# A change to a kernel

A Trainium2 kernel in raw Bass. Each change is traced through the code before it is run; then its result is given, and at the end why.

## The inputs

From the reference program:

~~~python
kernel_name = 'mk_flamingo_gated_d2_seqx_r8_3b70f5'
~~~

The reference program's inputs, by name, type and shape:

~~~text
x: float32 [32, 128, 128]
ctx_1024: float32 [32, 128, 128]
g_xattn: float32 [2]
g_ffn: float32 [2]
L0_xattn_ifgate_w: float32 [16, 384]
L0_xattn_ifgate_b: float32 [16]
L0_xattn_outnorm_w: float32 [128]
L0_ffn_W1: float32 [512, 128]
L0_ffn_b1: float32 [512]
L0_ffn_W2: float32 [128, 512]
L0_ffn_b2: float32 [128]
L1_ffn_gate_weight: float32 [8, 128]
L1_ffn_w1: float32 [8, 512, 128]
L1_ffn_b1: float32 [8, 512]
L1_ffn_w2: float32 [8, 128, 512]
L1_ffn_b2: float32 [8, 128]
~~~

## The kernel

This version passes the check below. Parts that the changes do not touch are left out, as marked.

~~~python
from contextlib import ExitStack
import concourse.bass as bass
import concourse.mybir as mybir
F32 = mybir.dt.float32
BF16 = mybir.dt.bfloat16
I32 = mybir.dt.int32
U32 = mybir.dt.uint32
ALU = mybir.AluOpType
ACT = mybir.ActivationFunctionType
AX = mybir.AxisListType.X
P = 128
B = 32
D = 128
NH, DH = 8, 16
HID = 512
NC = HID // P
E = 8
G4 = B // 4
TOK = B * P
KTH = 4 * 128 * 6
MAGIC = 12582912.0
BIG = 1e30
LN_EPS, NORM_EPS, BACKEND_EPS = 1e-5, 1e-6, 5e-5
GATE_CAP = 15.0
VW = DH + 1
RC = 32
CHUNKS = [(0, 32), (32, 32), (64, 32), (96, 16), (112, 16)]
NRC = len(CHUNKS)
R9 = 5 * 16
MIN, DIAG, LEFT, SCAN, CUT = range(5)
PLACE_0 = 7
BACK = [sum(5 * rows // 4 for _, rows in CHUNKS[:c]) for c in range(NRC)]
LEFT_DONE = [BACK[c] + 3 * CHUNKS[c][1] // 4 for c in range(NRC - 1)] + [BACK[-1] + 3]
CUT_DONE = [BACK[c] + 5 * CHUNKS[c][1] // 4 for c in range(NRC - 1)] + [BACK[-1] + 6 + CHUNKS[-1][1] // 4]
SHIFT = [31] + [29 - 2 * n for n in range(15)] + [0]
ROUNDS = len(SHIFT)
NS = 2
RW = P + 1
def program(nc, x, ctx_, g_x, g_f, if_w, if_b, on_w, a_w1, a_b1, a_w2, a_b2, gate_w, m_w1, m_b1, m_w2, m_b2, out):
    with ExitStack() as stack:
        def sb(name, shape, dt=F32):
            return stack.enter_context(nc.sbuf_tensor(name, shape, dt))
        def sem(name):
            return stack.enter_context(nc.semaphore(name))
        def dram(name, shape, dt):
            return nc.dram_tensor(name, shape, dt)
        xs = sb("xs", [P, B, D])
# ... lines 48 to 50 left out
        A = sb("A", [P, 16384])
        Bm = sb("Bm", [P, 14848])
        slab = sb("slab", [P, 2048])
        slab2 = sb("slab2", [P, 512])
        PS = stack.enter_context(nc.psum_tensor("PS", [P, 8, 512], F32))
        xn = xn_w1[:].rearrange("p (b d) -> p b d", b=B)
# ... lines 57 to 69 left out
        hid = A[:, 0:16384].rearrange("p (c t) -> p c t", c=NC)
        hq = Bm[:, 0:8192].bitcast(BF16).rearrange("p (c t) -> p c t", c=NC)
# ... lines 72 to 78 left out
        kb = A[:, 8192:16384].bitcast(BF16).rearrange("p (i j) -> p i j", i=P)
        rring = Bm[:, 0:2 * (RC + 1) * RW].rearrange("p (s r j) -> p s r j", s=2, r=RC + 1)
        o0 = 2 * (RC + 1) * RW
        r9 = Bm[:, o0:o0 + 9 * RW].rearrange("p (r j) -> p r j", r=9)
# ... lines 83 to 88 left out
        ch_d = Bm[:, o0:o0 + 512].bitcast(BF16).rearrange("p (r j) -> p r j", r=8)
        path = Bm[:, 0:4096].rearrange("p (b j) -> p b j", b=B)
# ... lines 91 to 105 left out
        iota2 = sb("iota2", [P, P])
# ... lines 107 to 116 left out
        bns = sb("bns", [P, B, 6])
# ... lines 118 to 140 left out
        qs = sb("qs", [P, 40])
# ... lines 142 to 148 left out
        ee = sb("ee", [B, P + 4])
        rowm = sb("rowm", [B, P])
        pathm = Bm[:, 4096:8192].rearrange("p (b j) -> p b j", b=B)
        hmm = sb("hmm", [P, 2, B])
        selw = A[:, 16000:16384].bitcast(BF16).rearrange("p (k n) -> p k n", k=3)
        eT = sb("eT", [P, 2, B])
        aa_tmp = Bm[:, 10752:14848].rearrange("p (b d) -> p b d", b=B)
        wraw = slab[:, 0:1024].rearrange("p (s c) -> p s c", s=2)
        wcp = slab[:, 1024:2048].rearrange("p (s c) -> p s c", s=2)
        lg = A[:, 15360:15616].rearrange("p (b e) -> p b e", b=B)
        gts = A[:, 15616:15872].rearrange("p (b e) -> p b e", b=B)
        gtT = A[0:32, 15872:16128].rearrange("p (s t) -> p s t", s=2)
        sel = sb("sel", [P, 16])
# ... lines 162 to 167 left out
        S = {n: sem(n) for n in (
# ... lines 169 to 171 left out
            "gates_summed", "gates_biased", "gates_capped", "nlf_ready", "cumsum_done", "a_ready", "a_turned",
            "m_ready", "m_turned", "m_tok_ready", "expnm_ready", "parts_ready", "mblk_ready", "vaug_ready",
            "kslot_ready", "qslot_ready", "ld_ready", "sc_ready", "exp_done", "prod_done", "av_done", "o_kept",
            "gain_ready", "norm_step", "onto_step", "osq_done", "osum_done", "osqrt_done", "x2_ready",
            "mm_ready", "mm_turned", "mm_global", "mm_spread", "scale_ready", "x_scaled", "xq_ready",
            "xq_turned", "xqT_kept", "aw_in", "w_scaled", "wq_ready", "wq_turned", "wq_kept",
            "ffn1_done", "gelu_done", "h_scaled", "hq_ready", "b2_added", "ffn2_done", "ffn2_added",
            "x3T_turned", "x3T_kept", "dsum_done", "dsq_ready", "dist_ready", "d_out", "row_done", "rowm_done",
            "r9_in", "back_done", "k_made", "k_in",
            "track_done", "e_turned", "e_kept", "path_ready", "expanded", "expanded_added",
            "raw_turned", "raw_kept", "w_split",
            "x4_turned", "x4_kept", "x4_split", "logits_done", "count_ready", "count_all", "gates_ready", "late_added", "bias_added", "gb_kept",
            "gt_turned", "gt_kept", "gb_done", "gb_added", "h_ready", "h_gelu", "h_high", "h_low_even", "h_low_odd", "y_ready",
            "y_added", "stored")}
        x_in = [sem(f"x_in{c}") for c in range(4)]
        ctx_in = [sem(f"ctx_in{c}") for c in range(4)]
        d_in = [sem(f"d_in{c}") for c in range(2)]
        raw_in = [sem(f"raw_in{c}") for c in range(2)]
        def bank(n, a=0, b=512):
            return PS[:, n, a:b]
        def bankb(n):
            return PS[:, n, 0:256].bitcast(BF16)
        def g4(ap, g):
            return ap[:, 4 * g:4 * g + 4]
        def four(ap):
            return ap.rearrange("p (k t) -> p k t", k=4)
        def rep(ap, n):
            return ap.unsqueeze(1).to_broadcast([ap.shape[0], n, ap.shape[1]])
        def heads(m):
            return oall[:, bass.ds(m * 4, 4), :].rearrange("p b (h w) -> p (b h) w", h=NH)
        def last(ap, n):
            return ap.unsqueeze(2).to_broadcast([ap.shape[0], ap.shape[1], n])
        def raw_load(pool, n):
            if n < E:
                dst, src = four(wraw[:, n % 2, :]), m_w1[n].rearrange("(c p) d -> p c d", c=NC)
            else:
                dst, src = wraw[:, n % 2, :], m_w2[n - E]
            pool.dma_start(dst, src).then_inc(raw_in[n % 2], 16)
        def steps_out(sp, c):
            first, rows = CHUNKS[c]
            h = rows // 4
            sp.wait_ge(S["back_done"], CUT_DONE[c])
            for q in range(4):
                sp.dma_start(kb[0:B, first + h * q:first + h * q + h], ch_d[32 * q:32 * q + 32, 0:h]).then_inc(S["k_in"], 16)
        def back(dve, c, stage, q0, q1):
            h = CHUNKS[c][1] // 4
            q = slice(q0, q1)
            end = c == NRC - 1
            def after(stage):
                dve.wait_ge(S["back_done"], BACK[c] + (stage if end else stage * h + q0) + 1)
            if stage == MIN:
                if q0 == 0:
                    dve.wait_ge(S["r9_in"], R9 * (c + 1))
                    if c >= 1:
                        dve.wait_ge(S["k_made"], c)
                ins = dve.tensor_tensor(ch_m[:, q], r9[:, q0:q1, 0:P], r9[:, q0:q1, 1:RW], ALU.min)
            elif stage == DIAG:
                ins = dve.tensor_tensor(ch_g[:, q], r9[:, q0:q1, 0:P], r9[:, q0:q1, 1:RW], ALU.is_le)
            elif stage == LEFT:
                after(MIN)
                ins = dve.tensor_tensor(ch_m[:, q], r9[:, q0 + 1:q1 + 1, 0:P], ch_m[:, q], ALU.is_ge)
            elif stage == SCAN:
                if not end:
                    dve.wait_ge(S["k_made"], c + 1)
                ks = ch_k[:, q].rearrange("p r j -> p (r j)")
                ins = dve.tensor_tensor_scan(ch_s[:, q, 1:RW].rearrange("p r j -> p (r j)"), ks, ks, 0.0, ALU.max, ALU.max)
            else:
                if end:
                    dve.wait_ge(S["back_done"], CUT_DONE[c] - 1)
                else:
                    after(SCAN)
                if c >= 1:
                    dve.wait_ge(S["k_in"], 64 * c)
                ins = dve.tensor_tensor(ch_d[:, q], ch_s[:, q, 1:RW], ch_s[:, q, 0:P], ALU.subtract)
            ins.then_inc(S["back_done"], 1)
        def back_part(dve, c, n):
            h = CHUNKS[c][1] // 4
            each = 1 if CHUNKS[c + 1][1] == RC else 2
            n -= PLACE_0
            first, wait = 3 * h // each, 3 * h // (1 + each)
            for k in range(each):
                if 0 <= n < first:
                    m = each * n + k
                elif first + wait <= n:
                    m = each * (n - wait) + k
                else:
# ... lines 258 to 262 left out
        def _(sp):
# ... lines 264 to 268 left out
            for c in range(4):
                sp.dma_start(xs[:, 8 * c:8 * c + 8], x[8 * c:8 * c + 8].rearrange("b t d -> t b d")).then_inc(x_in[c], 16)
                sp.dma_start(cs[:, 8 * c:8 * c + 8], ctx_[8 * c:8 * c + 8].rearrange("b t d -> t b d")).then_inc(ctx_in[c], 16)
                if c == 0:
                    for dst, src in small:
                        sp.dma_start(dst, src).then_inc(S["small_in"], 16)
            sp.wait_ge(S["consts_made"], 1)
            for k in range(4):
                sp.dma_start(b2blk[8 * k:8 * k + 8, k, :], m_b2).then_inc(S["b2_in"], 16)
            sp.wait_ge(S["q_turned"], G4)
            sp.dma_start(w1n.rearrange("p (c d) -> p c d", c=NC), a_w1.rearrange("(c p) d -> p c d", c=NC)).then_inc(S["aw_in"], 16)
            sp.dma_start(w2n, a_w2).then_inc(S["aw_in"], 16)
            for g in range(G4):
                sp.wait_ge(S["dist_ready"], g + 1)
                sp.dma_start(d_dram[4 * g:4 * g + 4].rearrange("b i j -> i b j"), g4(dist, g)).then_inc(S["d_out"], 16)
            sp.wait_ge(S["d_out"], 16 * G4)
            for c in range(2):
                sp.dma_start(dring[0:B, c], d_dram[:, RC * c:RC * c + RC]).then_inc(d_in[c], 16)
            for c, (first, rows) in enumerate(CHUNKS):
                if c >= 1:
                    sp.wait_ge(S["back_done"], LEFT_DONE[c - 1])
                sp.wait_ge(S["row_done"], first + rows)
                h = rows // 4
                above = rring[0:B, (c - 1) % 2, CHUNKS[c - 1][1]] if c else rring[0:B, 0, 0]
                sp.dma_start(r9[0:B, 0], above).then_inc(S["r9_in"], 16)
                for q in range(4):
                    lo = 0 if q else 1
                    sp.dma_start(r9[32 * q:32 * q + 32, lo:h + 1], rring[0:B, c % 2, h * q + lo:h * q + h + 1]).then_inc(S["r9_in"], 16)
                if c >= 1:
                    steps_out(sp, c - 1)
                if c < 2:
                    sp.dma_start(dring[0:B, c], d_dram[:, RC * (c + 2):RC * (c + 3)]).then_inc(d_in[c], 16)
            steps_out(sp, NRC - 1)
            for blk in range(2 * NS):
                sp.wait_ge(S["bias_added"], blk + 1)
                sp.dma_start(out[4 * blk:4 * blk + 4].rearrange("b t d -> t b d"), g4(xs, blk)).then_inc(S["stored"], 16)
            with sp.Fori(2 * NS, G4) as blk:
                sp.wait_ge(S["y_added"], blk * E + (E + 2))
                sp.dma_start(out[bass.ds(blk * 4, 4)].rearrange("b t d -> t b d"),
                             xs[:, bass.ds(blk * 4, 4)]).then_inc(S["stored"], 16)
            sp.wait_ge(S["stored"], 16 * G4)
        @block.gpsimd
        def _(pool):
            steps = [0]
            def link(ins):
                steps[0] += 1
                ins.then_inc(S["pool_step"], 1)
                pool.wait_ge(S["pool_step"], steps[0])
# ... lines 317 to 330 left out
            pool.affine_select(out=tri[:], in_=tri[:], compare_op=ALU.is_ge, fill=0.0, base=0, pattern=line, channel_multiplier=-1)
            pool.affine_select(out=neg[:], in_=neg[:], compare_op=ALU.is_ge, fill=-BIG, base=0, pattern=line, channel_multiplier=-1).then_inc(S["consts_made"], 1)
            for c in range(4):
                pool.wait_ge(ctx_in[c], 16)
# ... lines 335 to 339 left out
            def slot_keys(g, k):
                pool.wait_ge(S["sc_ready"], g * 8 + (2 * k + 2))
                pool.tensor_copy(kslot[:, k % 2, :], kT[:, bass.ds(g * 512 + k * P, P)]).then_inc(S["kslot_ready"], 1)
            def squares(m):
                pool.wait_ge(S["o_kept"], m * 8 + 10)
                o3 = heads(m)[:, :, 0:DH]
                pool.tensor_tensor(osq[:, bass.ds(m * 512, 512)].rearrange("p (m w) -> p m w", w=DH), o3, o3, ALU.mult).then_inc(S["osq_done"], 1)
            def chain(ins, m, i):
                ins.then_inc(S["onto_step"], 1)
                pool.wait_ge(S["onto_step"], m * 3 + i)
            def normed(m):
                pool.wait_ge(S["osum_done"], m + 1)
                t = osq[:, bass.ds(m * 512, 512)]
                f = fin[:, 1, bass.ds(m * 32, 32)]
                chain(pool.tensor_tensor(f, f, mhalf[:], ALU.pow), m, 1)
                chain(pool.tensor_tensor(t.rearrange("p (m w) -> p m w", w=DH), heads(m)[:, :, 0:DH], last(f, DH), ALU.mult), m, 2)
            def onto(m):
                t4 = four(osq[:, bass.ds(m * 512, 512)])
                chain(pool.tensor_tensor(t4, t4, rep(onw_b[:], 4), ALU.mult), m, 3)
                row = xs[:, bass.ds(m * 4, 4), :]
                pool.tensor_tensor(row, row, t4, ALU.add).then_inc(S["x2_ready"], 1)
# ... lines 361 to 368 left out
                slot_keys(g, 3)
                if g:
                    onto(g - 1)
            pool.wait_ge(S["scale_ready"], 2)
            pool.wait_ge(S["ln_done"], 2 * G4)
            pool.tensor_tensor(xs[:], xs[:], rep(ab2_b[:], B), ALU.add).then_inc(S["b2_added"], 1)
            raw_load(pool, 0)
            raw_load(pool, 1)
            pool.wait_ge(S["dsum_done"], G4)
            for n in range(2 * E):
                wh, wl = (w1h, w1l) if n < E else (w2h, w2l)
                pool.wait_ge(S["raw_kept"], n + 1)
                if n + 2 < 2 * E:
                    raw_load(pool, n + 2)
                src = four(wcp[:, n % 2, :])
                link(pool.tensor_scalar(wh[:, n % E], src, 1.0, 0.0, ALU.mult, ALU.add))
                pool.tensor_tensor(wl[:, n % E], src, wh[:, n % E], ALU.subtract).then_inc(S["w_split"], 1)
            pool.memset(ch_s[:, :, 0:1], 0.0)
            for c in range(NRC - 1):
# ... lines 388 to 391 left out
            for g in range(G4):
                pool.wait_ge(S["x4_kept"], g + 1)
                w = slice(512 * g, 512 * g + 512)
                pool.tensor_tensor(x4l[:, w], x4f[:, g % 2, :], x4h[:, w], ALU.subtract).then_inc(S["x4_split"], 1)
            def low(blk, e, c):
                pool.wait_ge(S["h_high"], blk * (E * NC) + (e * NC + c + 1))
                pool.tensor_tensor(hl[:, e % 2, c, :], hf[:, c, :], hh[:, e % 2, c, :], ALU.subtract)\
                    .then_inc(S["h_low_even" if c % 2 == 0 else "h_low_odd"], 1)
            with pool.Fori(0, NS) as blk:
                for e in range(E):
# ... lines 402 to 408 left out
        def _(act):
            steps = [0]
            def link(ins):
                steps[0] += 1
                ins.then_inc(S["act_step"], 1)
                act.wait_ge(S["act_step"], steps[0])
            def ln(n):
                for h in range(2):
                    act.wait_ge(S["bn_done"], 2 * n + h + 1)
                    act.activation(lnt[:, 5, 16 * h:16 * h + 16], lnt[:, 4, 16 * h:16 * h + 16], ACT.Sqrt, bias=cst[:, 0:1]).then_inc(S["ln_sqrt"], 1)
            act.sem_inc(S["exp_done"], 2)
            act.sem_inc(S["o_kept"], 2)
# ... lines 421 to 433 left out
            link(act.activation(nlf, pre[:, :, NH:2 * NH], ACT.Exp, scale=-GATE_CAP))
            act.activation(nlf, nlf, ACT.Ln, bias=cst[:, 3:4]).then_inc(S["nlf_ready"], 1)
            act.wait_ge(S["m_tok_ready"], 1)
            act.activation(expnm[:], expnm[:], ACT.Exp).then_inc(S["expnm_ready"], 1)
            act.wait_ge(S["scale_ready"], 1)
            act.activation(wtmp[:, 0:HID], w1n, ACT.Identity, scale=qs[:, 2:3], bias=cst[:, 2:3])
            act.activation(wtmp[:, HID:2 * HID], w2n, ACT.Identity, scale=qs[:, 3:4], bias=cst[:, 2:3]).then_inc(S["w_scaled"], 1)
            with act.Fori(0, G4) as g:
                def keep(m):
                    act.wait_ge(S["av_done"], g * 8 + (m + 3))
                    o = 2 * VW * (m % 2)
                    own = PS[:, 6 + m % 2, o:o + 4 * 7 * VW].rearrange("p (j w) -> p j w", j=4)[:, :, 0:VW]
                    act.activation(oall[:, bass.ds(g * 4 + m // 2, 1), 4 * VW * (m % 2):4 * VW * (m % 2) + 4 * VW]
                                   .rearrange("p b (j w) -> p (b j) w", j=4), own, ACT.Copy).then_inc(S["o_kept"], 1)
# ... lines 448 to 461 left out
            for c in range(4):
                act.wait_ge(S["ln_done"], G4 + 2 * c + 2)
                v = xn[:, 8 * c:8 * c + 8]
                act.activation(v, v, ACT.Identity, scale=qs[:, 8:9], bias=cst[:, 2:3]).then_inc(S["x_scaled"], 1)
            for n in range(2):
                act.wait_ge(S["wq_turned"], n + 1)
                dst = w1q if n == 0 else w2q.rearrange("p c d -> p (c d)")
                act.activation(dst, bankb(5 + n), ACT.Copy).then_inc(S["wq_kept"], 1)
            for nb in range(G4):
                act.wait_ge(S["xq_turned"], nb + 1)
                act.activation(xqT[:, 512 * nb:512 * nb + 512], bankb(nb % 2), ACT.Copy).then_inc(S["xqT_kept"], 1)
                for c in range(NC):
                    act.wait_ge(S["ffn1_done"], NC * nb + c + 1)
                    act.activation(hid[:, c, 512 * nb:512 * nb + 512], bank(2 + c), ACT.Gelu, scale=qs[:, 12:13],
                                   bias=small_t[:, 80 + c:81 + c]).then_inc(S["gelu_done"], 1)
            act.wait_ge(S["scale_ready"], 3)
            for nb in range(G4):
                v = hid[:, :, 512 * nb:512 * nb + 512]
                act.activation(v, v, ACT.Identity, scale=qs[:, 16:17], bias=cst[:, 2:3]).then_inc(S["h_scaled"], 1)
            ln(2)
            for g in range(G4 + 1):
# ... lines 483 to 490 left out
                    act.activation(g4(dist, g - 1), g4(dsq, g - 1), ACT.Sqrt).then_inc(S["dist_ready"], 1)
            for n in range(2 * E):
                if n >= 2:
                    act.wait_ge(S["w_split"], n - 1)
                act.wait_ge(S["raw_turned"], n + 1)
                act.activation(wcp[:, n % 2, :], bank(4 + n % 2), ACT.Copy).then_inc(S["raw_kept"], 1)
            ln(3)
            for g in range(G4):
                act.wait_ge(S["x4_turned"], g + 1)
                if g >= 2:
                    act.wait_ge(S["logits_done"], g - 1)
                    act.wait_ge(S["x4_split"], g - 1)
                act.activation(x4f[:, g % 2, :], bank(6 + g % 2), ACT.Copy)
                act.activation(x4h[:, 512 * g:512 * g + 512], bank(6 + g % 2), ACT.Copy).then_inc(S["x4_kept"], 1)
            def gelu(blk, e):
                for c in range(NC):
                    act.wait_ge(S["h_ready"], blk * (E * NC) + (e * NC + c + 1))
                    act.wait_ge(S["h_low_even" if c % 2 == 0 else "h_low_odd"], blk * (2 * E) + (2 * e + c // 2 + 1))
                    b1 = small_t[:, 48 + e * NC + c:49 + e * NC + c]
                    act.activation(hf[:, c, :], bank(c), ACT.Gelu_apprx_tanh, bias=b1).then_inc(S["h_gelu"], 1)
            def keep_y(blk, e):
                act.wait_ge(S["y_ready"], blk * E + (e + 3))
                act.activation(ykept[:, bass.ds(blk * (512 * E) + e * 512, 512)], bank(4 + e % 2), ACT.Copy).then_inc(S["y_added"], 1)
# ... lines 514 to 533 left out
        def _(dve):
            steps = [0]
            def link(ins):
                steps[0] += 1
                ins.then_inc(S["dve_step"], 1)
                dve.wait_ge(S["dve_step"], steps[0])
            def ts(out, a, s1, s2, op0, op1=ALU.bypass):
                return dve.tensor_scalar(out, a, s1, s2, op0, op1)
            def ln_stats(n, h):
                w = slice(16 * h, 16 * h + 16)
                t = lambda k: lnt[:, k, w]
                dve.tensor_tensor(t(0), bns[:, w, 1], bns[:, w, 4], ALU.add)
                dve.tensor_tensor(t(1), bns[:, w, 1], bns[:, w, 4], ALU.subtract)
                link(dve.tensor_tensor(t(2), bns[:, w, 2], bns[:, w, 5], ALU.add))
                ts(t(3), t(0), 0.5, None, ALU.mult)
                link(dve.tensor_tensor(t(6), t(1), t(1), ALU.mult))
                link(ts(t(6), t(6), 0.25, None, ALU.mult))
                dve.scalar_tensor_tensor(out=t(4), in0=t(2), scalar=1.0 / D, in1=t(6), op0=ALU.mult, op1=ALU.add).then_inc(S["bn_done"], 1)
            def ln_scales(n, h):
                w = slice(16 * h, 16 * h + 16)
                dve.wait_ge(S["ln_sqrt"], 2 * n + h + 1)
                link(dve.reciprocal(lnt[:, 7, w], lnt[:, 5, w]))
            def ln_apply(h, src, dst):
                for b in range(16 * h, 16 * h + 16):
                    ins = ts(dst[:, b, :], src[:, b, :], lnt[:, 3, b:b + 1], lnt[:, 7, b:b + 1], ALU.subtract, ALU.mult)
                    if b % 4 == 3:
                        ins.then_inc(S["ln_done"], 1)
            def ln(n, src, dst, src_ready=None):
                for h in range(2):
                    for b in range(16 * h, 16 * h + 16):
                        if src_ready is not None:
                            src_ready(b)
                        ins = dve.bn_stats(bns[:, b, :], src[:, b, :])
                    link(ins)
                    ln_stats(n, h)
                for h in range(2):
                    ln_scales(n, h)
                    ln_apply(h, src, dst)
            def spread(n):
                dve.wait_ge(S["mm_turned"], n + 1)
                link(dve.tensor_reduce(gq[0:2, 0:1], PS[0:2, 7, 0:P], AX, ALU.max))
                ts(gq[0:2, 2:4], identf[0:2, 0:2], gq[0:2, 0:1], None, ALU.mult).then_inc(S["mm_global"], 1)
                dve.wait_ge(S["mm_spread"], n + 1)
                link(dve.tensor_copy(mm[:, 2:4], bank(7, P, P + 2)))
            def affine(o):
                q = lambda k: qs[:, o + k:o + k + 1]
                link(dve.tensor_tensor(q(0), mm[:, 2:3], mm[:, 3:4], ALU.add))
                link(ts(q(1), q(0), 1.0 / 255.0, 1e-8, ALU.mult, ALU.max))
                link(dve.reciprocal(q(0), q(1)))
                link(ts(q(2), q(0), mm[:, 3:4], MAGIC, ALU.mult, ALU.add))
                link(ts(q(2), q(2), MAGIC, -128.0, ALU.subtract, ALU.add))
                link(ts(q(2), q(2), -128.0, 127.0, ALU.max, ALU.min))
                ts(q(3), q(2), -1.0, MAGIC + 127.0, ALU.mult, ALU.add)
                link(ts(q(2), q(2), -1.0, MAGIC - 128.0, ALU.mult, ALU.add))
# ... lines 588 to 615 left out
            def x_here(b):
                if b % 8 == 0:
                    dve.wait_ge(x_in[b // 8], 16)
# ... lines 619 to 665 left out
            def weights_of(g, k, half):
                u = g * 8 + (2 * k + half)
                dve.wait_ge(S["exp_done"], u + 3)
                dve.wait_ge(S["sc_ready"], u + 5)
                dve.wait_ge(S["av_done"], u + 1)
                dve.tensor_tensor(smat[:, half, :].rearrange("p (j c) -> p j c", j=2),
                                  decay[:, half, :].rearrange("p (j c) -> p j c", j=2),
                                  PS[:, 2 + 2 * half:4 + 2 * half, 0:256], ALU.mult).then_inc(S["prod_done"], 1)
            def slot_queries(g, k):
                dve.wait_ge(S["sc_ready"], g * 8 + (2 * k + 2))
                for r in range(2):
                    ins = ts(qslot[:, k % 2, r], qT[:, bass.ds(g * 512 + k * P, P)], pm[:, r:r + 1], None, ALU.mult)
                ins.then_inc(S["qslot_ready"], 1)
            def divisors(m):
                f = lambda k: fin[:, k, bass.ds(m * 32, 32)]
                dve.wait_ge(S["o_kept"], m * 8 + 10)
                s3 = heads(m)[:, :, DH:VW]
                chain(dve.scalar_tensor_tensor(out=f(0).unsqueeze(2), in0=s3, scalar=-1.0, in1=s3, op0=ALU.mult, op1=ALU.max), m, 1)
                chain(dve.scalar_tensor_tensor(out=f(0), in0=f(0), scalar=4 * BACKEND_EPS,
                                              in1=expnm[:].rearrange("p b h -> p (b h)")[:, bass.ds(m * 32, 32)],
                                              op0=ALU.add, op1=ALU.max), m, 2)
                dve.scalar_tensor_tensor(out=f(2), in0=f(0), scalar=NORM_EPS, in1=f(0), op0=ALU.mult, op1=ALU.mult)
            def mean_squares(m):
                f = lambda k: fin[:, k, bass.ds(m * 32, 32)]
                dve.wait_ge(S["osq_done"], m + 1)
                chain(dve.tensor_reduce(f(1), osq[:, bass.ds(m * 512, 512)].rearrange("p (m w) -> p m w", w=DH), AX, ALU.add), m, 3)
                dve.scalar_tensor_tensor(out=f(1), in0=f(1), scalar=1.0 / DH, in1=f(2), op0=ALU.mult, op1=ALU.add).then_inc(S["osum_done"], 1)
            def x_stats(m):
                dve.wait_ge(S["x2_ready"], m + 1)
                for k in range(4):
                    dve.bn_stats(bns[:].rearrange("p b s -> p (b s)")[:, bass.ds(m * 24 + 6 * k, 6)],
                                 xs[:].rearrange("p b d -> p (b d)")[:, bass.ds(m * 512 + P * k, P)])
            def x_range(m, w):
                op = ALU.max if w == 0 else ALU.min
                return dve.tensor_reduce(hmm[:, w, bass.ds(m * 4, 4)], xs[:, bass.ds(m * 4, 4), :], AX, op)
            def chain(ins, m, i):
                ins.then_inc(S["norm_step"], 1)
                dve.wait_ge(S["norm_step"], m * 3 + i)
# ... lines 704 to 756 left out
            link(dve.tensor_tensor(four(t), four(t), rep(onw_b[:], 4), ALU.mult))
            dve.tensor_tensor(g4(xs, m), g4(xs, m), four(t), ALU.add).then_inc(S["x2_ready"], 1)
            ln_stats(1, 0)
            x_stats(m)
# ... lines 761 to 767 left out
            link(ts(hmm[:, 1, :], hmm[:, 1, :], -1.0, None, ALU.mult))
            dve.tensor_reduce(mm[:, 0:2], hmm[:], AX, ALU.max).then_inc(S["mm_ready"], 1)
            ln_apply(0, xs, xn)
            spread(1)
# ... lines 772 to 778 left out
            for c in range(4):
                v = xn_w1[:, 1024 * c:1024 * c + 1024]
                dve.wait_ge(S["x_scaled"], c + 1)
                link(ts(v, v, qs[:, affine_x + 2:affine_x + 3], qs[:, affine_x + 3:affine_x + 4], ALU.max, ALU.min))
                ts(xq[:, 1024 * c:1024 * c + 1024], v, MAGIC, None, ALU.subtract).then_inc(S["xq_ready"], 1)
            for nb in range(G4):
                dve.wait_ge(S["gelu_done"], NC * (nb + 1))
                v = hid[:, :, 512 * nb:512 * nb + 512]
                dve.tensor_reduce(hmm[:, 0, NC * nb:NC * nb + NC], v, AX, ALU.max)
# ... lines 788 to 790 left out
            link(dve.tensor_reduce(mm[:, 4:5], hmm[:, 1, :], AX, ALU.min))
            ts(mm[:, 1:2], mm[:, 4:5], -1.0, None, ALU.mult).then_inc(S["mm_ready"], 1)
            spread(2)
            affine_h = 24
            affine(affine_h)
            link(dve.tensor_tensor(qs[:, 13:14], qs[:, affine_h + 1:affine_h + 2], qs[:, 1:2], ALU.mult))
            link(dve.tensor_tensor(qs[:, 13:14], qs[:, 13:14], tg[:, 2:3], ALU.mult))
            dve.tensor_copy(qs[:, 16:17], qs[:, affine_h:affine_h + 1]).then_inc(S["scale_ready"], 1)
            def add2(nb):
                dve.wait_ge(S["ffn2_done"], nb + 1)
                dve.scalar_tensor_tensor(out=g4(xs, nb), in0=four(bank(nb % 2)), scalar=qs[:, 13:14], in1=g4(xs, nb),
                                         op0=ALU.mult, op1=ALU.add).then_inc(S["ffn2_added"], 1)
            dve.wait_ge(S["b2_added"], 1)
            for nb in range(G4):
                v = hid[:, :, 512 * nb:512 * nb + 512]
                dve.wait_ge(S["h_scaled"], nb + 1)
                link(ts(v, v, qs[:, affine_h + 2:affine_h + 3], qs[:, affine_h + 3:affine_h + 4], ALU.max, ALU.min))
                ts(hq[:, :, 512 * nb:512 * nb + 512], v, MAGIC, None, ALU.subtract).then_inc(S["hq_ready"], 1)
                if nb >= 1:
                    add2(nb - 1)
            add2(G4 - 1)
            dve.wait_ge(S["ffn2_added"], G4)
            ln(2, xs, xn)
            for g in range(G4):
                dve.wait_ge(S["dsum_done"], g + 1)
                for k in range(4):
                    ins = ts(dsq[:, 4 * g + k, :], bank(2 + g % 2, P * k, P * k + P), aa[:, 4 * g + k:4 * g + k + 1], 0.0, ALU.add, ALU.max)
                ins.then_inc(S["dsq_ready"], 1)
            dve.wait_ge(S["d_out"], 16 * G4)
            rr = Bm[0:B, 0:2 * (RC + 1) * RW]
            link(dve.memset(rr, BIG))
            link(dve.memset(rring[0:B, 0, 0, 0:1], 0.0))
            dve.memset(ee[:], 2.0 * (P - 1))
            for c, (first, rows) in enumerate(CHUNKS):
                if c >= 2:
                    dve.wait_ge(S["r9_in"], R9 * (c - 1))
                for r in range(rows):
                    i = first + r
                    if i % RC == 0:
                        dve.wait_ge(d_in[i // RC % 2], 16 * (i // (2 * RC) + 1))
                    if c >= 1 and r == rows - 1:
                        dve.wait_ge(S["r9_in"], R9 * c)
                    if r:
                        above = rring[0:B, c % 2, r]
                    else:
                        above = rring[0:B, (c - 1) % 2, CHUNKS[c - 1][1]] if c else rring[0:B, 0, 0]
                    dve.tensor_tensor(rowm[:], above[:, 1:RW], above[:, 0:P], ALU.min).then_inc(S["rowm_done"], 1)
                    if c >= 1:
                        back_part(dve, c - 1, 2 * r)
                    dve.wait_ge(S["rowm_done"], i + 1)
                    dve.tensor_tensor_scan(rring[0:B, c % 2, r + 1, 1:RW], rowm[:], dring[0:B, i // RC % 2, i % RC], BIG, ALU.min, ALU.add)\
                        .then_inc(S["row_done"], 1)
                    if c >= 1:
                        back_part(dve, c - 1, 2 * r + 1)
                    dve.wait_ge(S["row_done"], i + 1)
                if c >= 1:
                    for n in range(2 * rows, 8 * RC):
# ... lines 848 to 852 left out
            dve.wait_ge(S["back_done"], LEFT_DONE[c])
            dve.tensor_tensor(ch_k[:, 0:h], rep(iota2[:], h), ch_g[:, 0:h], ALU.subtract).then_inc(S["back_done"], 1)
            dve.wait_ge(S["back_done"], LEFT_DONE[c] + 1)
            dve.tensor_tensor(ch_k[:, 0:h], ch_k[:, 0:h], ch_m[:, 0:h], ALU.mult).then_inc(S["back_done"], 1)
            dve.wait_ge(S["back_done"], LEFT_DONE[c] + 2)
            for q in range(h):
                back(dve, c, SCAN, q, q + 1)
            back(dve, c, CUT, 0, h)
            for i in reversed(range(P)):
                if i == P - 1:
                    dve.wait_ge(S["k_in"], 64 * NRC)
                dve.scalar_tensor_tensor(out=rowm[:], in0=iota2[0:B], scalar=ee[:, i + 1:i + 2], in1=kb[0:B, i, :],
                                         op0=ALU.is_le, op1=ALU.mult, accum_out=ee[:, i:i + 1]).then_inc(S["track_done"], 1)
                dve.wait_ge(S["track_done"], P - i)
            dve.wait_ge(S["e_turned"], 1)
            link(dve.tensor_copy(eT[:], bank(0, 0, 2 * B).rearrange("p (w b) -> p w b", w=2)))
            def path_of(g):
                for b in range(4 * g, 4 * g + 4):
                    ins = ts(pathm[:, b, :], iota2[:], eT[:, 1, b:b + 1], None, ALU.is_le)
                link(ins)
                for b in range(4 * g, 4 * g + 4):
                    ins = dve.scalar_tensor_tensor(out=path[:, b, :], in0=iota2[:], scalar=eT[:, 0, b:b + 1], in1=pathm[:, b, :],
                                                   op0=ALU.is_ge, op1=ALU.mult)
                ins.then_inc(S["path_ready"], 1)
            def add_expanded(g):
                dve.wait_ge(S["expanded"], g + 1)
                dve.scalar_tensor_tensor(out=g4(xs, g), in0=four(bank(1 + g % 2)), scalar=tg[:, 1:2], in1=g4(xs, g),
                                         op0=ALU.mult, op1=ALU.add).then_inc(S["expanded_added"], 1)
            def stats(g):
                dve.wait_ge(S["expanded_added"], g + 1)
                for b in range(4 * g, 4 * g + 4):
                    ins = dve.bn_stats(bns[:, b, :], xs[:, b, :])
                return ins
            path_of(0)
            for g in range(1, 6):
                path_of(g)
                add_expanded(g - 1)
                if g >= 2:
                    ins = stats(g - 2)
            link(ins)
            ln_stats(3, 0)
            path_of(6)
            add_expanded(5)
            ln_scales(3, 0)
            ln_apply(0, xs, x4)
            path_of(7)
            add_expanded(6)
            stats(4)
            stats(5)
            add_expanded(7)
            stats(6)
            link(stats(7))
            ln_stats(3, 1)
            ln_scales(3, 1)
            ln_apply(1, xs, x4)
# ... lines 908 to 915 left out
            def count(k):
                return dve.tensor_scalar(selw[:, k, :], lgf, cand[:, k:k + 1].bitcast(F32), None, ALU.is_lt, ALU.add, accum_out=sel[:, k:k + 1])
            def round_start(n):
                w = 3 if 0 < n < ROUNDS - 1 else 1
                if n:
                    link(dve.scalar_tensor_tensor(out=cand[:, 0:w], in0=digit[:, 0:w], scalar=SHIFT[n], in1=key.to_broadcast([P, w]),
                                                  op0=ALU.logical_shift_left, op1=ALU.bitwise_xor))
                for k in range(w):
                    ins = count(k)
                ins.then_inc(S["count_ready"], 1)
            def round_end(n):
                dve.wait_ge(S["count_all"], n + 1)
                if n == 0:
                    link(ts(sel[:, 4:5], bank(7, 0, 1), KTH - 1.0, None, ALU.is_gt))
                    link(dve.copy_predicated(key, sel[:, 4:5].bitcast(U32), ones32))
                    return
                w = 1 if n == ROUNDS - 1 else 3
                link(dve.tensor_scalar(sel[:, 8:8 + w], bank(7, 0, w), KTH - 1.0, None, ALU.is_le, ALU.add, accum_out=sel[:, 4:5]))
                link(ts(step, sel[:, 4:5], float(1 << SHIFT[n]), None, ALU.mult))
                link(dve.tensor_tensor(key, key, step, ALU.bitwise_xor))
            def gates():
                link(dve.scalar_tensor_tensor(out=gts, in0=lg, scalar=key.bitcast(F32), in1=lg, op0=ALU.is_ge, op1=ALU.mult))
                ts(gts, gts, tg[:, 3:4], None, ALU.mult).then_inc(S["gates_ready"], 1)
            def parts(blk, e):
                search = isinstance(blk, int) and blk < NS
                for c in range(NC):
# ... lines 942 to 947 left out
                    if not search and c % 2:
                        dve.wait_ge(S["h_high"], blk * (E * NC) + (e * NC + c + 1))
                        dve.tensor_tensor(hl[:, e % 2, c, :], hf[:, c, :], hh[:, e % 2, c, :], ALU.subtract).then_inc(S["h_low_odd"], 1)
                if search:
                    round_end(blk * E + e)
                    round_start(blk * E + e + 1)
            def gated_sum(blk, e):
                dve.wait_ge(S["y_ready"], blk * E + (e + 3))
                dve.wait_ge(S["y_added"], blk * E + (e + 2))
                for k in range(4):
                    row = xs[:].rearrange("p b d -> p (b d)")[:, bass.ds(blk * 512 + k * P, P)]
                    gate = gts.rearrange("p b e -> p (b e)")[:, bass.ds(blk * (4 * E) + (k * E + e), 1)]
                    ins = dve.scalar_tensor_tensor(out=row, in0=bank(4 + e % 2, P * k, P * k + P), scalar=gate, in1=row,
                                                   op0=ALU.mult, op1=ALU.add)
                ins.then_inc(S["y_added"], 1)
            def late_sum(blk, e):
                for k in range(4):
                    if e:
                        dve.wait_ge(S["late_added"], blk * (4 * E) + (4 * (e - 1) + k + 1 - 4 * E * NS))
                    row = xs[:].rearrange("p b d -> p (b d)")[:, bass.ds(blk * 512 + (k * P - 512 * NS), P)]
                    gate = gts.rearrange("p b e -> p (b e)")[:, bass.ds(blk * (4 * E) + (k * E + e - 4 * E * NS), 1)]
                    kept = ykept[:, bass.ds(blk * (512 * E) + (e * 512 + k * P - 512 * E * NS), P)]
                    dve.scalar_tensor_tensor(out=row, in0=kept, scalar=gate, in1=row,
                                             op0=ALU.mult, op1=ALU.add).then_inc(S["late_added"], 1)
            def bias_sum(blk):
                rows = slice(512 * blk, 512 * blk + 512) if isinstance(blk, int) else bass.ds(blk * 512, 512)
                row = xs[:].rearrange("p b d -> p (b d)")[:, rows]
                return dve.tensor_tensor(row, row, gbias[:, rows], ALU.add)
# ... lines 976 to 1012 left out
            def spread(n):
                pe.wait_ge(S["mm_ready"], n + 1)
                pe.transpose(PS[0:2, 7, 0:P], mm[:, 0:2], identf[:]).then_inc(S["mm_turned"], 1)
                pe.wait_ge(S["mm_global"], n + 1)
                pe.matmul(bank(7, P, P + 2), ones[0:2, :], gq[0:2, 2:4], start=True, stop=True).then_inc(S["mm_spread"], 1)
# ... lines 1018 to 1068 left out
                def weigh(k, half):
                    u = g * 8 + (2 * k + half)
                    pe.wait_ge(S["prod_done"], u + 3)
                    pe.wait_ge(S["o_kept"], u + 1)
                    for j in range(4):
                        v6 = vaug[:, bass.ds(g * 4 + k, 1), 2 * VW * half:2 * VW * half + 6 * VW].rearrange("p b w -> p (b w)")
                        ins = pe.matmul(bank(6 + half, 6 * VW * j, 6 * VW * (j + 1)), smat[:, half, P * j:P * j + P], v6, start=True, stop=True)
                    ins.then_inc(S["av_done"], 1)
# ... lines 1077 to 1185 left out
            def hidden(blk, e):
                xw = slice(512 * blk, 512 * blk + 512) if isinstance(blk, int) else bass.ds(blk * 512, 512)
                for c in range(NC):
                    pe.wait_ge(S["h_gelu"], blk * (E * NC) + (e * NC + c + 1))
                    pe.matmul(bank(c), w1h[:, e, c, :], x4h[:, xw], start=True, stop=False)
                    pe.matmul(bank(c), w1h[:, e, c, :], x4l[:, xw], start=False, stop=False)
                    pe.matmul(bank(c), w1l[:, e, c, :], x4h[:, xw], start=False, stop=True).then_inc(S["h_ready"], 1)
                    if isinstance(blk, int) and c == 1 and blk * E + e < ROUNDS:
                        counts(blk * E + e)
            def outputs(blk, e):
                pe.wait_ge(S["y_added"], blk * E + (e + 1))
                for c in range(NC):
                    pe.wait_ge(S["h_low_even" if c % 2 == 0 else "h_low_odd"], blk * (2 * E) + (2 * e + c // 2 + 3))
                    for k in range(4):
                        o = bank(4 + e % 2, P * k, P * k + P)
                        t = slice(P * k, P * k + P)
                        pe.matmul(o, hh[:, e % 2, c, t], w2h[:, e, c, :], start=(c == 0 and k == 0), stop=False, skip_group_check=True)
                        pe.matmul(o, hh[:, e % 2, c, t], w2l[:, e, c, :], start=False, stop=False, skip_group_check=True)
                        ins = pe.matmul(o, hl[:, e % 2, c, t], w2h[:, e, c, :], start=False, stop=(c == NC - 1), skip_group_check=True)
                ins.then_inc(S["y_ready"], 1)
            def counts(n):
                w = 1 if n in (0, ROUNDS - 1) else 3
                pe.wait_ge(S["count_ready"], n + 1)
                pe.matmul(bank(7, 0, w), ones[:], sel[:, 0:w], start=True, stop=True).then_inc(S["count_all"], 1)
            def gated_bias(e):
                if e - 1 < G4:
                    if e >= 2:
                        pe.wait_ge(S["gt_kept"], e - 1)
                    pe.transpose(PS[0:32, 6, 0:P], gts[:, 4 * e - 4:4 * e, :].rearrange("p b e -> p (b e)"), identf[:]).then_inc(S["gt_turned"], 1)
                if e >= 2:
                    if e >= 3:
                        pe.wait_ge(S["gb_kept"], e - 2)
                    pe.matmul(bank(7), gtT[:, (e - 2) % 2, :], b2blk[:].rearrange("p k d -> p (k d)"), start=True, stop=True).then_inc(S["gb_done"], 1)
# ... lines 1219 to 1244 left out
_INS = ['x', 'ctx_1024', 'g_xattn', 'g_ffn', 'L0_xattn_ifgate_w', 'L0_xattn_ifgate_b', 'L0_xattn_outnorm_w', 'L0_ffn_W1',
        'L0_ffn_b1', 'L0_ffn_W2', 'L0_ffn_b2', 'L1_ffn_gate_weight', 'L1_ffn_w1', 'L1_ffn_b1', 'L1_ffn_w2', 'L1_ffn_b2']
_OUTS = [((32, 128, 128), 'float32')]
def kernel(**inputs):
# ... lines 1249 to 1254 left out
    for name in _INS:
        a = _np.ascontiguousarray(inputs[name])
        arrays[f"in_{name}_dram"] = a
        args.append(nc.dram_tensor(f"in_{name}_dram", a.shape, _mybir.dt.from_np(a.dtype), kind="ExternalInput").ap())
    for i, (shape, dtype) in enumerate(_OUTS):
        dt = _mybir.dt.from_np(_np.dtype(dtype))
        args.append(nc.dram_tensor(f"out_{i}_dram", shape, dt, kind="ExternalOutput").ap())
# ... lines 1262 to 1266 left out
~~~

## The check

Each version is built for the chip and then run in the instruction-level simulator with its race detector on. The run must end, and the outputs must be finite and agree with the reference within bounds. A version can fail by a data race, a semaphore race, a deadlock, NaN or inf, wrong values, a read of memory that it has not written, or a refusal by the build. The simulator fills memory that was never written with NaN and refuses most reads of bytes that still belong to an earlier tile.

## Change 1, to the kernel above

~~~diff
--- before.py
+++ after.py
@@ -28,7 +28,7 @@
 NRC = len(CHUNKS)
 R9 = 5 * 16
 MIN, DIAG, LEFT, SCAN, CUT = range(5)
-PLACE_0 = 7
+PLACE_0 = 9
 BACK = [sum(5 * rows // 4 for _, rows in CHUNKS[:c]) for c in range(NRC)]
 LEFT_DONE = [BACK[c] + 3 * CHUNKS[c][1] // 4 for c in range(NRC - 1)] + [BACK[-1] + 3]
 CUT_DONE = [BACK[c] + 5 * CHUNKS[c][1] // 4 for c in range(NRC - 1)] + [BACK[-1] + 6 + CHUNKS[-1][1] // 4]
@@ -152,6 +152,7 @@
         hmm = sb("hmm", [P, 2, B])
         selw = A[:, 16000:16384].bitcast(BF16).rearrange("p (k n) -> p k n", k=3)
         eT = sb("eT", [P, 2, B])
+        ec = sb("ec", [P, B])
         aa_tmp = Bm[:, 10752:14848].rearrange("p (b d) -> p b d", b=B)
         wraw = slab[:, 0:1024].rearrange("p (s c) -> p s c", s=2)
         wcp = slab[:, 1024:2048].rearrange("p (s c) -> p s c", s=2)
@@ -175,10 +176,10 @@
             "gain_ready", "norm_step", "onto_step", "osq_done", "osum_done", "osqrt_done", "x2_ready",
             "mm_ready", "mm_turned", "mm_global", "mm_spread", "scale_ready", "x_scaled", "xq_ready",
             "xq_turned", "xqT_kept", "aw_in", "w_scaled", "wq_ready", "wq_turned", "wq_kept",
-            "ffn1_done", "gelu_done", "h_scaled", "hq_ready", "b2_added", "ffn2_done", "ffn2_added",
+            "ffn1_done", "gelu_done", "h_scaled", "h_cut", "hq_ready", "b2_added", "ffn2_done", "ffn2_added",
             "x3T_turned", "x3T_kept", "dsum_done", "dsq_ready", "dist_ready", "d_out", "row_done", "rowm_done",
             "r9_in", "back_done", "k_made", "k_in",
-            "track_done", "e_turned", "e_kept", "path_ready", "expanded", "expanded_added",
+            "track_done", "e_turned", "e_kept", "far_ready", "path_ready", "expanded", "expanded_added",
             "raw_turned", "raw_kept", "w_split",
             "x4_turned", "x4_kept", "x4_split", "logits_done", "count_ready", "count_all", "gates_ready", "late_added", "bias_added", "gb_kept",
             "gt_turned", "gt_kept", "gb_done", "gb_added", "h_ready", "h_gelu", "h_high", "h_low_even", "h_low_odd", "y_ready",
@@ -186,6 +187,7 @@
         x_in = [sem(f"x_in{c}") for c in range(4)]
         ctx_in = [sem(f"ctx_in{c}") for c in range(4)]
         d_in = [sem(f"d_in{c}") for c in range(2)]
+        k_last = [sem(f"k_last{q}") for q in range(4)]
         raw_in = [sem(f"raw_in{c}") for c in range(2)]
         def bank(n, a=0, b=512):
             return PS[:, n, a:b]
@@ -207,12 +209,13 @@
             else:
                 dst, src = wraw[:, n % 2, :], m_w2[n - E]
             pool.dma_start(dst, src).then_inc(raw_in[n % 2], 16)
-        def steps_out(sp, c):
+        def steps_out(sp, c, parts=range(3, -1, -1)):
             first, rows = CHUNKS[c]
             h = rows // 4
             sp.wait_ge(S["back_done"], CUT_DONE[c])
-            for q in range(4):
-                sp.dma_start(kb[0:B, first + h * q:first + h * q + h], ch_d[32 * q:32 * q + 32, 0:h]).then_inc(S["k_in"], 16)
+            for q in parts:
+                arrived = S["k_in"] if c < NRC - 1 else k_last[q]
+                sp.dma_start(kb[0:B, first + h * q:first + h * q + h], ch_d[32 * q:32 * q + 32, 0:h]).then_inc(arrived, 16)
         def back(dve, c, stage, q0, q1):
             h = CHUNKS[c][1] // 4
             q = slice(q0, q1)
@@ -287,18 +290,19 @@
             for c, (first, rows) in enumerate(CHUNKS):
                 if c >= 1:
                     sp.wait_ge(S["back_done"], LEFT_DONE[c - 1])
-                sp.wait_ge(S["row_done"], first + rows)
                 h = rows // 4
                 above = rring[0:B, (c - 1) % 2, CHUNKS[c - 1][1]] if c else rring[0:B, 0, 0]
-                sp.dma_start(r9[0:B, 0], above).then_inc(S["r9_in"], 16)
                 for q in range(4):
+                    sp.wait_ge(S["row_done"], first + h * (q + 1))
+                    if q == 0:
+                        sp.dma_start(r9[0:B, 0], above).then_inc(S["r9_in"], 16)
                     lo = 0 if q else 1
                     sp.dma_start(r9[32 * q:32 * q + 32, lo:h + 1], rring[0:B, c % 2, h * q + lo:h * q + h + 1]).then_inc(S["r9_in"], 16)
                 if c >= 1:
                     steps_out(sp, c - 1)
                 if c < 2:
                     sp.dma_start(dring[0:B, c], d_dram[:, RC * (c + 2):RC * (c + 3)]).then_inc(d_in[c], 16)
-            steps_out(sp, NRC - 1)
+            steps_out(sp, NRC - 1, (3, 1))
             for blk in range(2 * NS):
                 sp.wait_ge(S["bias_added"], blk + 1)
                 sp.dma_start(out[4 * blk:4 * blk + 4].rearrange("b t d -> t b d"), g4(xs, blk)).then_inc(S["stored"], 16)
@@ -372,6 +376,10 @@
             pool.wait_ge(S["scale_ready"], 2)
             pool.wait_ge(S["ln_done"], 2 * G4)
             pool.tensor_tensor(xs[:], xs[:], rep(ab2_b[:], B), ALU.add).then_inc(S["b2_added"], 1)
+            for nb in range(G4):
+                w = slice(512 * nb, 512 * nb + 512)
+                pool.wait_ge(S["h_cut"], nb + 1)
+                pool.tensor_scalar(hq[:, :, w], hid[:, :, w], 1.0, -MAGIC, ALU.mult, ALU.add).then_inc(S["hq_ready"], 1)
             raw_load(pool, 0)
             raw_load(pool, 1)
             pool.wait_ge(S["dsum_done"], G4)
@@ -494,6 +502,12 @@
                     act.wait_ge(S["w_split"], n - 1)
                 act.wait_ge(S["raw_turned"], n + 1)
                 act.activation(wcp[:, n % 2, :], bank(4 + n % 2), ACT.Copy).then_inc(S["raw_kept"], 1)
+            steps_out(act, NRC - 1, (2, 0))
+            act.wait_ge(S["e_kept"], 1)
+            for g in range(G4):
+                for b in range(4 * g, 4 * g + 4):
+                    ins = act.activation(pathm[:, b, :], iota2[:], ACT.Abs, bias=ec[:, b:b + 1])
+                ins.then_inc(S["far_ready"], 1)
             ln(3)
             for g in range(G4):
                 act.wait_ge(S["x4_turned"], g + 1)
@@ -800,25 +814,40 @@
                 dve.wait_ge(S["ffn2_done"], nb + 1)
                 dve.scalar_tensor_tensor(out=g4(xs, nb), in0=four(bank(nb % 2)), scalar=qs[:, 13:14], in1=g4(xs, nb),
                                          op0=ALU.mult, op1=ALU.add).then_inc(S["ffn2_added"], 1)
+            def x3_stats(g):
+                dve.wait_ge(S["ffn2_added"], g + 1)
+                for b in range(4 * g, 4 * g + 4):
+                    ins = dve.bn_stats(bns[:, b, :], xs[:, b, :])
+                return ins
             dve.wait_ge(S["b2_added"], 1)
             for nb in range(G4):
                 v = hid[:, :, 512 * nb:512 * nb + 512]
                 dve.wait_ge(S["h_scaled"], nb + 1)
-                link(ts(v, v, qs[:, affine_h + 2:affine_h + 3], qs[:, affine_h + 3:affine_h + 4], ALU.max, ALU.min))
-                ts(hq[:, :, 512 * nb:512 * nb + 512], v, MAGIC, None, ALU.subtract).then_inc(S["hq_ready"], 1)
-                if nb >= 1:
-                    add2(nb - 1)
-            add2(G4 - 1)
-            dve.wait_ge(S["ffn2_added"], G4)
-            ln(2, xs, xn)
+                ts(v, v, qs[:, affine_h + 2:affine_h + 3], qs[:, affine_h + 3:affine_h + 4], ALU.max, ALU.min).then_inc(S["h_cut"], 1)
+                if nb >= 3:
+                    add2(nb - 3)
+                if nb >= 4:
+                    ins = x3_stats(nb - 4)
+            link(ins)
+            ln_stats(2, 0)
+            for nb in range(G4 - 3, G4):
+                add2(nb)
+                x3_stats(nb - 1)
+                if nb == G4 - 3:
+                    ln_scales(2, 0)
+            link(x3_stats(G4 - 1))
+            ln_stats(2, 1)
+            ln_apply(0, xs, xn)
+            ln_scales(2, 1)
+            ln_apply(1, xs, xn)
             for g in range(G4):
                 dve.wait_ge(S["dsum_done"], g + 1)
                 for k in range(4):
                     ins = ts(dsq[:, 4 * g + k, :], bank(2 + g % 2, P * k, P * k + P), aa[:, 4 * g + k:4 * g + k + 1], 0.0, ALU.add, ALU.max)
                 ins.then_inc(S["dsq_ready"], 1)
             dve.wait_ge(S["d_out"], 16 * G4)
-            rr = Bm[0:B, 0:2 * (RC + 1) * RW]
-            link(dve.memset(rr, BIG))
+            dve.memset(rring[0:B, 0, 0, 1:RW], BIG)
+            link(dve.memset(rring[0:B, :, :, 0:1], BIG))
             link(dve.memset(rring[0:B, 0, 0, 0:1], 0.0))
             dve.memset(ee[:], 2.0 * (P - 1))
             for c, (first, rows) in enumerate(CHUNKS):
@@ -859,20 +888,25 @@
                 back(dve, c, SCAN, q, q + 1)
             back(dve, c, CUT, 0, h)
             for i in reversed(range(P)):
-                if i == P - 1:
-                    dve.wait_ge(S["k_in"], 64 * NRC)
+                first, rows = CHUNKS[-1]
+                if i >= first and (P - 1 - i) % (rows // 4) == 0:
+                    dve.wait_ge(k_last[(i - first) // (rows // 4)], 16)
+                elif i == first - 1:
+                    dve.wait_ge(S["k_in"], 64 * (NRC - 1))
                 dve.scalar_tensor_tensor(out=rowm[:], in0=iota2[0:B], scalar=ee[:, i + 1:i + 2], in1=kb[0:B, i, :],
                                          op0=ALU.is_le, op1=ALU.mult, accum_out=ee[:, i:i + 1]).then_inc(S["track_done"], 1)
                 dve.wait_ge(S["track_done"], P - i)
             dve.wait_ge(S["e_turned"], 1)
-            link(dve.tensor_copy(eT[:], bank(0, 0, 2 * B).rearrange("p (w b) -> p w b", w=2)))
+            ends = bank(0, 0, 2 * B).rearrange("p (w b) -> p w b", w=2)
+            link(dve.tensor_copy(eT[:, 0, :], ends[:, 0]))
+            dve.tensor_tensor(ec[:], eT[:, 0, :], ends[:, 1], ALU.add)
+            link(dve.tensor_tensor(eT[:, 1, :], ends[:, 1], eT[:, 0, :], ALU.subtract))
+            link(ts(eT[:, 1, :], eT[:, 1, :], 0.5, None, ALU.mult))
+            ts(ec[:], ec[:], -0.5, None, ALU.mult).then_inc(S["e_kept"], 1)
             def path_of(g):
+                dve.wait_ge(S["far_ready"], g + 1)
                 for b in range(4 * g, 4 * g + 4):
-                    ins = ts(pathm[:, b, :], iota2[:], eT[:, 1, b:b + 1], None, ALU.is_le)
-                link(ins)
-                for b in range(4 * g, 4 * g + 4):
-                    ins = dve.scalar_tensor_tensor(out=path[:, b, :], in0=iota2[:], scalar=eT[:, 0, b:b + 1], in1=pathm[:, b, :],
-                                                   op0=ALU.is_ge, op1=ALU.mult)
+                    ins = ts(path[:, b, :], pathm[:, b, :], eT[:, 1, b:b + 1], None, ALU.is_le)
                 ins.then_inc(S["path_ready"], 1)
             def add_expanded(g):
                 dve.wait_ge(S["expanded"], g + 1)
@@ -883,22 +917,18 @@
                 for b in range(4 * g, 4 * g + 4):
                     ins = dve.bn_stats(bns[:, b, :], xs[:, b, :])
                 return ins
-            path_of(0)
-            for g in range(1, 6):
+            for g in range(G4):
                 path_of(g)
-                add_expanded(g - 1)
+                if g >= 1:
+                    add_expanded(g - 1)
                 if g >= 2:
                     ins = stats(g - 2)
-            link(ins)
-            ln_stats(3, 0)
-            path_of(6)
-            add_expanded(5)
-            ln_scales(3, 0)
+                if g == 5:
+                    link(ins)
+                    ln_stats(3, 0)
+                if g == 6:
+                    ln_scales(3, 0)
             ln_apply(0, xs, x4)
-            path_of(7)
-            add_expanded(6)
-            stats(4)
-            stats(5)
             add_expanded(7)
             stats(6)
             link(stats(7))
~~~

### Trace

1. The hunks in order.
   - `PLACE_0` 7 to 9.
   - New `ec` [P, B] fp32.
   - New semaphores `h_cut`, `far_ready` and `k_last[0..3]`.
   - `steps_out` takes `parts`; the last chunk signals `k_last[q]`.
   - SP waits on `row_done` per quarter before each `r9` DMA, and its last `steps_out` does (3, 1).
   - Pool takes over `hq` from `hid`.
   - ACT issues parts (2, 0) and writes `pathm` with Abs.
   - DVE: the `hq` loop is reordered with `x3_stats`; `rring` gets smaller memsets; the track loop gets new waits; `eT`/`ec` arithmetic changes; `path_of` is one compare; the expand loop is reordered.

2. `PLACE_0`. For chunk 0 during chunk 1, h=8, each=1, first=24, wait=12. Pieces run from n=9 to 9+24+12+16=61, inside the 64 slots. For chunk 2 during chunk 3, each=2, first=12, wait=8, so 9+12+8+8=37 passes 32, as 35 did before; `for n in range(2 * rows, 8 * RC)` takes the tail. For chunk 3, 9+6+4+4=23 of 32. The body of `back_part` is partly left out. The constant only moves where pieces fall, since their order stays and the waits they rely on stand inside `back` and move with them.

3. `r9` DMAs by quarter. Quarter q reads ring rows up to h*q+h, and ring row r+1 is written by row r, so `row_done >= first + h*(q+1)` covers it. Chunk 1, q=0: 40, ring rows 1..8, written by rows 32..39. Chunk 4, q=3: 112+16=128. The `above` row belongs to the previous chunk (or to the memset), so 40 is more than enough. Could the early DMAs overwrite `r9` while it is being read? Its readers are MIN, DIAG and LEFT of c-1, and SP first waits `LEFT_DONE[c - 1]`, for example 24 for c=1, the count after all three stages.

4. Can `r9_in` now mix chunks? DVE waits `R9 * c` at the last row of chunk c while chunk c's own increments may be arriving. Those DMAs are issued only after LEFT of c-1, whose MIN waited for exactly R9*c. The 80*c was therefore complete before any new increment, and a wait for 80*c cannot be met by a partial mixture. The `dring` refill follows q=3, whose wait equals the old full one.

5. `k_in` and `k_last`. Chunks 0..3 give 64 each, 256 in all. CUT of chunk 4 waits 64*4, and the track loop waits `64 * (NRC - 1)`=256 at i=111. In the last chunk h=4. i=127 waits k_last[15//4=3], 123 waits [2], 119 waits [1], 115 waits [0]. Each semaphore gets one DMA of 16: q 3 and 1 from SP, q 2 and 0 from ACT. Both issuers wait `CUT_DONE[4]`. ACT may issue HWDGE copies, and since every semaphore has a single DMA, the Trainium skill's warning in "DMA: Bandwidth & Descriptors" on two DMAs sharing one semaphore does not bite.

6. Does ACT blocking there close a cycle? ACT has finished all 16 `raw_kept`; Pool then needs only `raw_kept` to finish its split and reach its `k_made` work. DVE needs `k_made`, not ACT, up to CUT. Next, `e_kept` comes from DVE after `e_turned`, which follows the track loop. DVE then waits `far_ready`, which ACT gives before `ln(3)`. The chain is acyclic.

7. Pool's `hq`. DVE clips `v` and increments `h_cut`; Pool waits nb+1, reads `hid`, writes `hq` in SBUF, legal for GpSimd. v*1.0 - MAGIC is exact, the same integers as before. Who could overwrite `hid` or `hq` before Pool or PE is done? `hq_ready`=8 leads to `ffn2_done`=8, `add2(7)` and `x3_stats(7)`, before `ln_apply` writes `xn`. Pool's raw loads merely move later. DVE reaches add2(0) at nb=3 with four `h_cut` given, so Pool can feed PE, and nothing in Pool's loop awaits `add2`.

8. LN 2. In the loop add2 covers 0..4 and stats cover 0..3, that is batches 0..15, then `link(ins)` and `ln_stats(2, 0)`. The tail does add2(5), stats 4, `ln_scales(2, 0)`, add2(6), stats 5, add2(7), stats 6, stats 7. `x3_stats(g)` waits `ffn2_added` g+1. ACT's `ln(2)` waits `bn_done` 5 and 6, matching. The halves of `lnt` and `bns` are disjoint, and the second `reciprocal` is linked before its apply.

9. Memsets. Is some ring cell now read unwritten? Columns 1.. of rows 1..32 are written by the scan before any read. Column 0 of both slots is BIG, and slot 0 row 0 has BIG in 1:RW, then 0.0 in column 0. Row 0 of slot 1, columns 1.., would be the gap, but `lo = 1` for q=0 and `above` for r=0 takes the previous chunk's last row, so nobody reads it. The unlinked first memset precedes a linked one on DVE, whose queue the skill's "PSUM — Partial Sum Buffer" calls strict FIFO; the read comes two linked instructions later.

10. Path test. With S and T the two ends, eT1=(T-S)/2 and ec=-(S+T)/2. |j+ec| <= eT1 is exactly S<=j<=T, and empty if T<S, as before. Values are small integers and halves, exact in fp32; Abs is a cheap function. Each DVE op takes at most one PSUM operand. `ec` is written, two linked ops follow, then it is scaled and signals `e_kept`. Both ops that change eT1 are linked.

11. `pathm` is Bm 4096:8192, inside the old ring. ACT writes it after `e_kept`, which follows DVE's waits on every `r9_in`. ACT writes all eight groups early; those bytes were ring space, and `path` is 0:4096, disjoint. The readers wait `far_ready` g+1.

12. Expand loop. At g=5 stats(3) has run, so `link(ins)` covers batches 0..15. g=6 and g=7 give stats 4 and 5, then `ln_apply(0)`, add 7, stats 6 and 7. Moving `ln_apply(0)` after add_expanded(6) would stall only if PE turned `x4` before expanding group 6; those PE lines are left out, so no finding rests on them.

13. No fault follows from the printed lines. The riskiest new access is ACT's write of `pathm` over ring bytes, closed by `act.wait_ge(S["e_kept"], 1)`; next is the early `r9` DMA, closed by the `LEFT_DONE[c - 1]` wait. A pass is the forecast, with residual doubt over PE's hidden order.

Verdict before the run: it passes the check (chance of passing: 84 in 100).

### Result

The version passed the check.

## Why change 1 passed

A near version failed with a data race:

~~~text
RaceCondition: Single-core race (core 0)
READ(Bm) without proper synchronization with prior op WRITE(Bm) which is DVE instruction #618, but this READ is only synchronized with DVE instructions through #617. The current op is SDMA packets on HWDGE queue of SP (qSPDynamicHW) engines 0,1,2,3,4,5,6,7,8,9,10,11,12,13,14,15 (#33 on engine 0).
Prior Instruction I-2798 : DVE Memset wait:S[d_out]>=128 out=[dt.float32@Bm_set+1:[[14848, 32], [1, 128]]] mode=Const constant=1900671690 
[cut]
~~~

From that version to this one:

~~~diff
--- before.py
+++ after.py
@@ -293,7 +293,8 @@
                 h = rows // 4
                 above = rring[0:B, (c - 1) % 2, CHUNKS[c - 1][1]] if c else rring[0:B, 0, 0]
-                sp.dma_start(r9[0:B, 0], above).then_inc(S["r9_in"], 16)
                 for q in range(4):
                     sp.wait_ge(S["row_done"], first + h * (q + 1))
+                    if q == 0:
+                        sp.dma_start(r9[0:B, 0], above).then_inc(S["r9_in"], 16)
                     lo = 0 if q else 1
                     sp.dma_start(r9[32 * q:32 * q + 32, lo:h + 1], rring[0:B, c % 2, h * q + lo:h * q + h + 1]).then_inc(S["r9_in"], 16)
~~~

The easiest place to break is the copy of `above` into `r9[0:B, 0]` for chunk 0. There `above` is `rring[0:B, 0, 0]`, whose columns 1 to 128 DVE fills with `dve.memset(rring[0:B, 0, 0, 1:RW], BIG)`. For c = 0 the guard `if c >= 1` skips the `LEFT_DONE` wait, and SP's earlier `d_out` wait says nothing about a memset that DVE issues after its own `d_out` wait.

In this version the copy stands inside `if q == 0`, after `sp.wait_ge(S["row_done"], first + h * (q + 1))`. For chunk 0 that is `row_done` >= 8. The first scan comes after the memsets and their links, so the count orders the SP read behind them.

The near version issued the same copy before the quarter loop, with no `row_done` wait. Its message fits: an SP DMA reads Bm, the prior write is DVE #618, a Memset on 32 partitions of [1, 128] at Bm+1, and the read is synchronized only through #617. Moving the copy below the first wait is the whole difference. The passing kernel had `sp.wait_ge(S["row_done"], first + rows)` before it, 32 for chunk 0.

Deciding rule, from the message and the code: with no drain or barrier between, a DMA's read needs a semaphore wait that covers the engine write it reads. The near fault on a chip: not run.

The trace in hindsight. The forecast was right. Step 3 decided it: the quarter's `row_done` wait covers the ring rows and the `above` row, memset included. It ran chunk 1 (40) and chunk 4 (128), not chunk 0, where the first wait is 8 and no `LEFT_DONE` wait exists. Step 13 closes the early `r9` DMA with `LEFT_DONE[c - 1]`; that wait protects the old `r9` contents for c >= 1, while the `row_done` wait orders the read of the ring. Steps 2, 6 and 12 leaned on left-out lines of `back_part`, Pool and PE; the pass settles, for the simulator, the open doubt about PE's order in step 12.

To carry over. When one wait for a whole chunk is split into waits per part, check that every DMA it used to precede still follows one of them, and run the first trip, where guards such as `if c >= 1` drop the other waits and the source is a memset.
